# A change to a kernel

A Trainium2 kernel in raw Bass. Each change is traced through the code before it is run; then its result is given, and at the end why.

## The inputs

From the reference program:

~~~python
kernel_name = 'mk_lm_tower_d1_tok_ids1024_r4_ae537c'
~~~

The reference program's inputs, by name, type and shape:

~~~text
x: int32 [2, 2048]
L0_tok_emb_table: float32 [64, 179]
L0_tok_proj_w: float32 [77, 2112]
L0_tok_proj_b: float32 [77]
L0_tok_window: float32 [64]
L0_attn_Wq: float32 [256, 256]
L0_attn_bq: float32 [256]
L0_attn_Wk: float32 [256, 256]
L0_attn_bk: float32 [256]
L0_attn_Wv: float32 [256, 256]
L0_attn_bv: float32 [256]
L0_ffn_router_w: float32 [256, 8]
L0_ffn_router_b: float32 [8]
L0_ffn_w1: float32 [8, 256, 512]
L0_ffn_b1: float32 [8, 512]
L0_ffn_w2: float32 [8, 512, 256]
L0_ffn_b2: float32 [8, 256]
~~~

## The kernel

This version passes the check below. Parts that the changes do not touch are left out, as marked.

~~~python
from contextlib import ExitStack
import numpy as np
import concourse.bass as bass
from concourse import mybir
ALU = mybir.AluOpType
ACT = mybir.ActivationFunctionType
AX = mybir.AxisListType
F32 = mybir.dt.float32
F16 = mybir.dt.float16
BF16 = mybir.dt.bfloat16
I32 = mybir.dt.int32
P = 128
B, L = 2, 2048
TOK = B * L
V, NF, FR = 64, 33, 33
H, DE = 256, 179
DS = H - DE
NFP = 17
KZ = V + FR + 1
GRP, NG = 512, TOK // 512
NT = TOK // P
TPG = GRP // P
WCTX = 2
WIN = GRP + 2 * WCTX
KEYS = P + 2 * WCTX
EVEN = KZ - 2
HW = WIN // 2
OW = H + 8 + 1
E, FF = 8, 512
CAP = 1280
ST = CAP // P
HS = ST // 2
HALF = HS * P
CH = HALF // 2
FT = FF // P
STAGES = 10
EXTRA = 384
XB = 3
GB = 4
HALVES = 2 * E
RING = 16
ROW = H + 16
META = E + 1
FAR = 32768.0
CHUNKS = ((0, 2), (2, 2), (4, 2), (6, 1), (7, 1))
TILES_AFTER = {1: (-1, 2), 2: (-1, 3), 4: (-1, 4), 5: (0, 0), 7: (0, 1)}
EPS = 1e-5
DFT_SCALE = 256.0
X_SCALE = 16.0
W_SCALE = 256.0
FRAMES_PER_BANK = 512 // (2 * NFP)
C_DFT = 0
C_IOTA = C_DFT + 4 * NFP
C_PART = C_IOTA + P
C_ID = C_PART + 1
C_TRI = C_ID + P
C_SUM = C_TRI + P
C_ROW97 = C_SUM + (NG // 2) ** 2
C_TOK = C_ROW97 + KZ
C_PREF = C_TOK + NT
C_BASE = C_PREF + E
C_LIM = C_BASE + E
C_DUMP = C_LIM + E
C_PAD = C_DUMP + 2 * NT
NCONST = C_PAD + ST
def wait(eng, sem, value):
    if isinstance(value, int) and value <= 0:
        return
    eng.wait_ge(sem, value)
def build(nc, ids_frames, ids_win, window, emb, proj_w, proj_b, wq, wk, wv, bqk, bv, wr, br,
          w1, b1, w2, b2, consts, frames_of, masks, out):
    with ExitStack() as ctx:
        def sb(name, shape, dt=F32):
            return ctx.enter_context(nc.sbuf_tensor(name, shape, dt))
        def sem(name):
            return ctx.enter_context(nc.semaphore(name))
# ... lines 77 to 82 left out
        before = sb("before", [P, E])
# ... lines 84 to 89 left out
        reg_h = sb("reg_h", [P, NT * OW])
# ... lines 91 to 95 left out
        def carve(region, at, parts, dims, dt=F32, first=0):
            size = {F32: 4, I32: 4, F16: 2, BF16: 2}[dt]
            n = int(np.prod(dims))
            words = (n * size + 3) // 4
            ap = region[first:first + parts, at:at + words]
            if dt != F32:
                ap = ap.bitcast(dt)
            if len(dims) > 1:
                names = [f"d{i}" for i in range(len(dims))]
                ap = ap.rearrange(f"p ({' '.join(names)}) -> p {' '.join(names)}",
                                  **{m: d for m, d in zip(names[1:], dims[1:])})
            return ap
# ... lines 108 to 119 left out
        zall = carve(reg_z, 0, KZ, [NG, WIN])
# ... lines 121 to 130 left out
        mask = carve(reg_a, 0, P, [4, TPG, KEYS])
        used = 4 * TPG * KEYS
        def work(parts, dims, dt=F32):
            nonlocal used
            ap = carve(reg_a, used, parts, dims, dt)
            used += (int(np.prod(dims)) * (2 if dt in (F16, BF16) else 4) + 3) // 4
            return ap
        u = work(KZ, [WIN])
        zq = work(KZ, [GRP])
        gT = work(KZ, [GRP])
        sm = work(P, [TPG, KEYS])
        pr = work(P, [TPG, KEYS])
        zm, zm_odd = (carve(reg_a, used - k * TPG * KEYS, KZ, [2, HW]) for k in (1, 2))
        prT = work(P, [GRP])
        prE = work(2 * WCTX, [TPG, 32])
        ut = work(P, [TPG + 1, KZ])
        yT = work(KZ, [GRP])
        inv_std = work(KZ, [2, WIN])
        sd = work(NG // 2, [2, HW])
        rinv = work(NG // 2, [2, HW])
        bcur = work(KZ, [KZ])
        mx = work(P, [TPG])
        nmx = work(P, [TPG])
        psum_row = work(P, [TPG])
        prec = work(P, [TPG])
        warm = work(P, [2])
        assert used <= 8960
        qT, kT, tvT = (carve(reg_a, 4 * TPG * KEYS + k, P, [2, B, KZ]) for k in (
            WIN + GRP, WIN, WIN + 2 * GRP + 2 * TPG * KEYS))
        cut = 0
        def route(dims, dt=F32):
            nonlocal cut
            ap = carve(reg_r, cut, P, dims, dt)
            cut += int(np.prod(dims))
            return ap
        lg, ex, c1, p2, c2, far, cell = (route([8, E]) for _ in range(7))
        oh = route([2, 8, E])
# ... lines 168 to 181 left out
        ball = sb("ball", [KZ, B, KZ])
# ... lines 183 to 193 left out
        epsr = sb("epsr", [P, 1])
        r16 = sb("r16", [P, NT])
        hout = carve(reg_p, 0, P, [2, TPG, H])
        b2s = carve(reg_p, 0, P, [E, H])
        bank = [ctx.enter_context(nc.psum_tensor(f"bank{i}", [P, 512], F32)) for i in range(8)]
        bank_s = [bank[0], bank[1]]
        ranks = bank[5][:, 0:8 * E]
        slot_rows = nc.dram_tensor("slot_rows", [E * CAP + 2 * TOK, ROW], F32, kind="Internal").ap()
        slot_x = slot_rows.bitcast(F16)
        inv_dram = nc.dram_tensor("inv_rows", [NG, WIN], F32, kind="Internal").ap()
        ld_con_first = sem("ld_con_first")
        ld_con, ld_ids, ld_emb, ld_pw = sem("ld_con"), sem("ld_ids"), sem("ld_emb"), sem("ld_pw")
        ld_proj, ld_zc, ld_mask = sem("ld_proj"), sem("ld_zc"), sem("ld_mask")
# ... lines 207 to 216 left out
        v_done, v_chain, tb_centred, b_done, b_ready = (sem(n) for n in (
            "v_done", "v_chain", "tb_centred", "b_done", "b_ready"))
        tvT_done, tvT_ready, lr_done, tabs_ready = (sem(n) for n in (
            "tvT_done", "tvT_ready", "lr_done", "tabs_ready"))
        z_ready, mz_done, zm_ready, zm_used, sd_ready, rinv_ready, inv_landed, one_landed = (sem(n) for n in (
            "z_ready", "mz_done", "zm_ready", "zm_used", "sd_ready", "rinv_ready", "inv_landed", "one_landed"))
        u_ready, g_done, g_ready, s_done, masked, max_ready, nmax_ready = (sem(n) for n in (
            "u_ready", "g_done", "g_ready", "s_done", "masked", "max_ready", "nmax_ready"))
        exp_done, rec_ready, probs_ready, ut_done, ut_ready, pt_done = (sem(n) for n in (
            "exp_done", "rec_ready", "probs_ready", "ut_done", "ut_ready", "pt_done"))
        prT_ready, mix_done, mix_ready, zq_ready, o_done, hc_ready = (sem(n) for n in (
            "prT_ready", "mix_done", "mix_ready", "zq_ready", "o_done", "hc_ready"))
        stats_ready = sem("stats_ready")
        hout_ready, scaled, pair_hi, stage_free = (sem(n) for n in (
            "hout_ready", "scaled", "pair_hi", "stage_free"))
        var_chain, r_ready, x_hi, x_lo, rows_sent, fill_ready, filled = (sem(n) for n in (
            "var_chain", "r_ready", "x_hi", "x_lo", "rows_sent", "fill_ready", "filled"))
        rt_chain, logits_ready, exps_ready, counts_ready, ranks_done, ranks_read, slots_ready = (sem(n) for n in (
# ... lines 235 to 247 left out
        def chunk_tiles(c):
            first, n = CHUNKS[c]
            return range(TPG * first, TPG * (first + n))
        def ended(g):
            return [c for c, (first, n) in enumerate(CHUNKS) if first + n - 1 == g]
        def chunk_of(n):
            return next(c for c in range(len(CHUNKS)) if n in chunk_tiles(c))
# ... lines 255 to 262 left out
        def load_stage(eng, n):
            src, k = ((w1_v, 2), (w2_v, FT))[n % 2]
            eng.dma_start(stage[n].rearrange("p (k c) -> p k c", k=k), src[:, n // 2, :, :]
                          ).then_inc(ld_stage[n % STAGES], 16)
# ... lines 267 to 270 left out
        def _(sp):
# ... lines 272 to 292 left out
            for n in range(2, STAGES):
                load_stage(sp, n)
            sp.dma_start(mask, masks).then_inc(ld_mask, 16)
            for n in range(STAGES, 2 * E):
                sp.wait_ge(stage_free, n - STAGES + 1)
                load_stage(sp, n)
            sp.dma_start(inv_std[KZ - 1:KZ, :, :], frames_of[FR:FR + 1, 0:2, :]).then_inc(one_landed, 16)
            def send_inverse(half):
                sp.wait_ge(rinv_ready, half + 1)
                sp.dma_start(inv_dram[half * (NG // 2):(half + 1) * (NG // 2), :],
                             rinv.rearrange("p h w -> p (h w)")).then_inc(rows_sent, 16)
                sp.wait_ge(rows_sent, 16 * (half + 1))
            def spread_inverse(g):
                wait(sp, u_ready, 2 * (g - 1))
                wait(sp, inv_landed, 32 * g)
                src = inv_dram[g:g + 1, :]
                sp.dma_start(inv_std[0:EVEN, g % 2, :], src.partition_broadcast(EVEN)).then_inc(inv_landed, 16)
                sp.dma_start(inv_std[EVEN:KZ - 1, g % 2, :], src).then_inc(inv_landed, 16)
            def send_residual(g):
                sp.wait_ge(hout_ready, (g + 1) * TPG)
                sp.dma_start(out[g * TPG:(g + 1) * TPG, :, :].rearrange("t p c -> p t c"),
                             hout[:, g % 2, :, :]).then_inc(hout_sent[g % 2], 16)
            def fill(first):
                sp.wait_ge(fill_ready, 2)
                for e in range(first, first + 2):
                    sp.dma_start(slot_rows[e * CAP:(e + 1) * CAP, :].rearrange("(p t) c -> p t c", p=P),
                                 x2w[:, 0:ST, :]).then_inc(filled, 16)
# ... lines 320 to 391 left out
        def _(act):
            act.wait_ge(t_zero, 3)
            nc.scalar.activation(warm[:, 0:1], sixteen[:, 0:1], ACT.Sqrt)
            def pair_high(n):
                act.wait_ge(ld_stage[n % STAGES], 16 * (n // STAGES + 1))
                nc.scalar.activation(stage[n], stage[n], ACT.Copy, scale=W_SCALE).then_inc(scaled, 1)
                act.wait_ge(scaled, n + 1)
                nc.scalar.activation((w1s, w2s)[n % 2][:, 0, n // 2, :, :].rearrange("p k c -> p (k c)"), stage[n],
                                     ACT.Copy).then_inc(pair_hi, 1)
# ... lines 401 to 405 left out
            nc.scalar.activation(root.rearrange("p f j -> p (f j)"), sq_floor, ACT.Sqrt,
                                 scale=1.0 / DFT_SCALE ** 2).then_inc(root_done, 1)
            pair_high(0)
            pair_high(1)
            act.wait_ge(m_done, 1)
            nc.scalar.activation(mall[:, :, :].rearrange("p b k -> p (b k)"), bank[5][0:KZ, 0:B * KZ],
                                 ACT.Copy).then_inc(m_ready, 1)
            pair_high(2)
            act.wait_ge(q_done, 1)
            nc.scalar.activation(qT[:, :, :, :].rearrange("p j b k -> p (j b k)"), bank[6][:, 0:2 * B * KZ],
                                 ACT.Copy).then_inc(qk_copied, 1)
            act.wait_ge(k_done, 1)
            nc.scalar.activation(kT[:, :, :, :].rearrange("p j b k -> p (j b k)"), bank[7][:, 0:2 * B * KZ],
                                 ACT.Copy).then_inc(qk_copied, 1)
            pair_high(3)
            pair_high(4)
            act.wait_ge(b_done, 1)
            nc.scalar.activation(ball[:, :, :].rearrange("p b k -> p (b k)"), bank[4][0:KZ, 0:B * KZ],
                                 ACT.Copy, scale=H ** -0.5).then_inc(b_ready, 1)
            for half in range(2):
                for n in (range(5, 8), range(8, 12))[half]:
                    pair_high(n)
                act.wait_ge(zm_used, NG // 2 * (half + 1))
                wait(act, rinv_ready, half)
                for hf in range(2):
                    nc.scalar.activation(sd[:, hf, :], bank[2 + hf][0:NG // 2, 0:HW], ACT.Sqrt, scale=1.0 / H,
                                         bias=epsr[0:NG // 2, 0:1]).then_inc(sd_ready, 1)
            nc.scalar.activation(warm[:, 1:2], epsr[:, :], ACT.Exp)
            def copy_g(g):
                act.wait_ge(g_done, g + 1)
                wait(act, s_done, g)
                nc.scalar.activation(gT, bank[4][0:KZ, :], ACT.Copy).then_inc(g_ready, 1)
            def copy_ut(g):
                act.wait_ge(ut_done, g + 1)
                wait(act, mix_done, g)
                nc.scalar.activation(ut[:, 0:TPG, :].rearrange("p t k -> p (t k)"), bank[5][:, 0:TPG * KZ],
                                     ACT.Copy).then_inc(ut_ready, 1)
                nc.scalar.activation(ut[0:2 * WCTX, TPG, :], bank[5][0:2 * WCTX, TPG * KZ:(TPG + 1) * KZ],
                                     ACT.Copy).then_inc(ut_ready, 1)
            def exps(g, t):
                if t == 0:
                    act.wait_ge(nmax_ready, g + 1)
                    wait(act, pt_done, g)
                nc.scalar.activation(pr[:, t, :], sm[:, t, :], ACT.Exp, bias=nmx[:, t:t + 1],
                                     accum_out=psum_row[:, t:t + 1]).then_inc(exp_done, 1)
            def copy_prT(g):
                act.wait_ge(pt_done, g + 1)
                wait(act, mix_done, g)
                nc.scalar.activation(prT, bank[3][:, :], ACT.Copy).then_inc(prT_ready, 1)
                nc.scalar.activation(prE.rearrange("p t q -> p (t q)"), bank[7][0:2 * WCTX, EXTRA:EXTRA + TPG * 32],
                                     ACT.Copy).then_inc(prT_ready, 1)
            def rows_high(c, tiles):
                act.wait_ge(r_ready, c + 1)
                act.wait_ge(filled, 16 * (E + 1))
                for n in tiles:
                    if n >= RING:
                        old = chunk_of(n - RING)
                        act.wait_ge(sent_low[old], 16 * len(chunk_tiles(old)))
                        act.wait_ge(sent_high[old], 16 * len(chunk_tiles(old)))
                    nc.scalar.activation(x2[:, n % RING, 0:H], hc[:, n, 0:H], ACT.Copy,
                                         scale=r16[:, n:n + 1]).then_inc(x_hi, 1)
            def residual_rows(g):
                wait(act, hout_sent[g % 2], 16 * (g // 2))
                for t in range(TPG):
                    n = TPG * g + t
                    act.wait_ge(hc_ready, n + 1)
                    nc.scalar.activation(hout[:, g % 2, t, :], hc[:, n, 0:H], ACT.Identity,
                                         bias=hc[:, n, OW - 1:OW]).then_inc(hout_ready, 1)
            def route_exps(c):
                n = len(chunk_tiles(c))
                act.wait_ge(logits_ready, c + 1)
                nc.scalar.activation(ex[:, 0:n, :], lg[:, 0:n, :], ACT.Exp).then_inc(exps_ready, 1)
            def attend(g):
                more, more2 = g + 1 < NG, g + 2 < NG
                tiles = [n for c in ended(g - 1) for n in chunk_tiles(c)]
                act.wait_ge(mix_done, g + 1)
                wait(act, o_done, TPG * g)
                nc.scalar.activation(yT, bank[2][0:KZ, :], ACT.Copy).then_inc(mix_ready, 1)
                if g:
                    residual_rows(g - 1)
                if more:
                    copy_ut(g + 1)
                if g == 0:
                    act.wait_ge(stage_free, 2 * E)
                for c in ended(g - 1):
                    route_exps(c)
                for t in range(TPG):
                    n = TPG * g + t
                    act.wait_ge(o_done, n + 1)
                    nc.scalar.activation(hc[:, n, :], bank[6 + t % 2][:, 0:OW], ACT.Copy).then_inc(hc_ready, 1)
                    if more and t < 2:
                        exps(g + 1, 2 * t)
                        exps(g + 1, 2 * t + 1)
                    if tiles and t >= 2:
                        rows_high(ended(g - 1)[0], tiles[3 * t - 6:3 * t - 3])
                if more:
                    copy_prT(g + 1)
                if more2:
                    copy_g(g + 2)
                if tiles:
                    rows_high(ended(g - 1)[0], tiles[6:])
            copy_g(0)
            pair_high(12)
            copy_ut(0)
            for t in range(TPG):
                exps(0, t)
            pair_high(13)
# ... lines 513 to 546 left out
        def _(dve):
            chain = {}
            def then(ins, s):
                chain[id(s)] = chain.get(id(s), 0) + 1
                ins.then_inc(s, 1)
                dve.wait_ge(s, chain[id(s)])
# ... lines 553 to 615 left out
            def times_z(g):
                dve.wait_ge(mz_done, g + 1)
                if g >= 2:
                    dve.wait_ge(zm_used, g - 1)
                bk, to = ((0, zm), (6, zm_odd))[g % 2]
                for hf in range(2):
                    nc.vector.tensor_tensor(to[:, hf, :], bank[bk + hf][0:KZ, 0:HW],
                                            zall[:, g, hf * HW:(hf + 1) * HW], ALU.mult).then_inc(zm_ready, 1)
            def invert(half):
                dve.wait_ge(sd_ready, 2 * (half + 1))
                wait(dve, rows_sent, 16 * half)
                nc.vector.reciprocal(rinv.rearrange("p h w -> p (h w)"),
                                     sd.rearrange("p h w -> p (h w)")).then_inc(rinv_ready, 1)
# ... lines 629 to 634 left out
            dve.wait_ge(tvT_done, 1)
            nc.vector.tensor_copy(tvT[:, :, :, :].rearrange("p k b z -> p (k b z)"),
                                  bank[5][:, 0:2 * B * KZ]).then_inc(tvT_ready, 1)
            times_z(6)
            times_z(7)
            def normed(g):
                dve.wait_ge(b_ready, 1)
                wait(dve, ut_done, g)
                nc.vector.tensor_copy(bcur, ball[:, g // (NG // B), :]).then_inc(u_ready, 1)
                dve.wait_ge(one_landed, 16)
                dve.wait_ge(inv_landed, 32 * (g + 1))
                nc.vector.tensor_tensor(u, zall[:, g, :], inv_std[:, g % 2, :], ALU.mult).then_inc(u_ready, 1)
            def scores(g):
                dve.wait_ge(s_done, g + 1)
                wait(dve, exp_done, TPG * g)
                m = mask[:, g % 4, :, :]
                for hf in range(2):
                    nc.vector.tensor_tensor(sm[:, 2 * hf:2 * hf + 2, :],
                                            bank_s[hf][:, 0:2 * KEYS].rearrange("p (t k) -> p t k", t=2),
                                            m[:, 2 * hf:2 * hf + 2, :], ALU.add).then_inc(masked, 1)
                dve.wait_ge(masked, 2 * (g + 1))
                nc.vector.tensor_reduce(mx, sm, AX.X, ALU.max).then_inc(max_ready, 1)
                dve.wait_ge(max_ready, g + 1)
                nc.vector.tensor_scalar(nmx, mx, -1.0, None, ALU.mult).then_inc(nmax_ready, 1)
            def probs(g):
                dve.wait_ge(exp_done, TPG * (g + 1))
                nc.vector.reciprocal(prec, psum_row).then_inc(rec_ready, 1)
                dve.wait_ge(rec_ready, g + 1)
                nc.vector.tensor_tensor(pr, pr, prec.unsqueeze(2).to_broadcast([P, TPG, KEYS]),
                                        ALU.mult).then_inc(probs_ready, 1)
            def queries(g):
                wait(dve, o_done, TPG * g)
                nc.vector.tensor_copy(zq, zall[:, g, WCTX:WCTX + GRP]).then_inc(zq_ready, 1)
            def spreads(g):
                for t in range(TPG):
                    n = TPG * g + t
                    dve.wait_ge(hc_ready, n + 1)
                    nc.vector.bn_stats(stats[:, n, :], hc[:, n, 0:H]).then_inc(stats_ready, 1)
            tt, ts, red = nc.vector.tensor_tensor, nc.vector.tensor_scalar, nc.vector.tensor_reduce
            stt, copy = nc.vector.scalar_tensor_tensor, nc.vector.tensor_copy
            var_steps, rt_steps = [0], [0]
            def var_step(ins):
                ins.then_inc(var_chain, 1)
                var_steps[0] += 1
                return var_steps[0]
            def step(ins):
                ins.then_inc(rt_chain, 1)
                rt_steps[0] += 1
                return rt_steps[0]
            def deviation(c):
                tiles = chunk_tiles(c)
                dve.wait_ge(stats_ready, tiles[-1] + 1)
                at_ = slice(tiles[0], tiles[-1] + 1)
                d, v, hv, r, out_r = gap[:, at_], var2[:, at_], half_v[:, at_], seed[:, at_], r16[:, at_]
                step_ = var_step(tt(d, stats[:, at_, 1], stats[:, at_, 4], ALU.subtract))
                sum_ = var_step(tt(v, stats[:, at_, 2], stats[:, at_, 5], ALU.add))
                dve.wait_ge(var_chain, step_)
                step_ = var_step(stt(d, d, H / 4.0, d, ALU.mult, ALU.mult))
                dve.wait_ge(var_chain, step_)
                step_ = var_step(tt(v, v, d, ALU.add))
                dve.wait_ge(var_chain, step_)
                step_ = var_step(ts(v, v, 1.0 / (H * X_SCALE ** 2), EPS / X_SCALE ** 2, ALU.mult, ALU.add))
                dve.wait_ge(var_chain, step_)
                step_ = var_step(ts(r.bitcast(I32), v.bitcast(I32), -0.5, float(0x5f3759df), ALU.mult, ALU.add))
                for turn in range(3):
                    dve.wait_ge(var_chain, step_)
                    step_ = var_step(tt(hv, r, v, ALU.mult))
                    dve.wait_ge(var_chain, step_)
                    step_ = var_step(stt(hv, hv, -0.5, r, ALU.mult, ALU.mult))
                    dve.wait_ge(var_chain, step_)
                    if turn < 2:
                        step_ = var_step(stt(r, hv, 1.5, r, ALU.add, ALU.mult))
                    else:
                        stt(out_r, hv, 1.5, r, ALU.add, ALU.mult).then_inc(r_ready, 1)
                dve.wait_ge(r_ready, c + 1)
            def over_e(v, n):
                return v[:, 0:n].unsqueeze(2).to_broadcast([P, n, E])
            def over_t(col, n):
                return con[:, col:col + E].unsqueeze(1).to_broadcast([P, n, E])
            def first_choice(c):
                tiles = chunk_tiles(c)
                n, at_ = len(tiles), slice(tiles[0], tiles[-1] + 1)
                l, c_ = lg[:, 0:n, :], c1[:, 0:n, :]
                dve.wait_ge(rt_chain, rt_steps[0]) if rt_steps[0] else None
                done = step(stt(l, hc[:, at_, H:H + E], 1.0 / X_SCALE,
                                r16[:, at_].unsqueeze(2).to_broadcast([P, n, E]), ALU.mult, ALU.mult))
                dve.wait_ge(rt_chain, done)
                done = step(tt(l, l, br_s[:, :].unsqueeze(1).to_broadcast([P, n, E]), ALU.add))
                dve.wait_ge(rt_chain, done)
                done = step(red(vm[:, 0:n], l, AX.X, ALU.max))
                dve.wait_ge(rt_chain, done)
                tt(l, l, over_e(vm, n), ALU.subtract).then_inc(logits_ready, 1)
                dve.wait_ge(logits_ready, c + 1)
                done = step(stt(c_, l, 0.0, over_t(C_PREF, n), ALU.is_ge, ALU.mult))
                dve.wait_ge(rt_chain, done)
                done = step(red(k1[:, 0:n], c_, AX.X, ALU.max))
                dve.wait_ge(rt_chain, done)
                done = step(tt(oh[:, 0, 0:n, :], c_, over_e(k1, n), ALU.is_equal))
                dve.wait_ge(rt_chain, done)
            def second_choice(c):
                tiles = chunk_tiles(c)
                n, at_ = len(tiles), slice(tiles[0], tiles[-1] + 1)
                p_, c_ = p2[:, 0:n, :], c2[:, 0:n, :]
                a, b = oh[:, 0, 0:n, :], oh[:, 1, 0:n, :]
                dve.wait_ge(exps_ready, c + 1)
                done = step(stt(p_, a, -2.0, ex[:, 0:n, :], ALU.mult, ALU.add))
                dve.wait_ge(rt_chain, done)
                m_done_ = step(red(m2_[:, 0:n], p_, AX.X, ALU.max))
                dve.wait_ge(rt_chain, m_done_)
                done = step(tt(c_, p_, over_e(m2_, n), ALU.is_equal))
                dve.wait_ge(rt_chain, done)
                done = step(tt(c_, c_, over_t(C_PREF, n), ALU.mult))
                den_done = step(ts(den[:, 0:n], m2_[:, 0:n], 1.0, X_SCALE * W_SCALE, ALU.add, ALU.mult))
                dve.wait_ge(rt_chain, done)
                done = step(red(k2[:, 0:n], c_, AX.X, ALU.max))
                dve.wait_ge(rt_chain, done)
                done = step(tt(b, c_, over_e(k2, n), ALU.is_equal))
                dve.wait_ge(rt_chain, done)
                tt(counts[:, at_, :], a, b, ALU.add).then_inc(counts_ready, 1)
                done = step(nc.vector.reciprocal(wa[:, 0:n], den[:, 0:n]))
                dve.wait_ge(rt_chain, done)
                done = step(tt(wb[:, 0:n], m2_[:, 0:n], wa[:, 0:n], ALU.mult))
                first = step(tt(both[:, 0, 0:n, :], a, over_e(wa, n), ALU.mult))
                dve.wait_ge(rt_chain, done)
                done = step(tt(both[:, 1, 0:n, :], b, over_e(wb, n), ALU.mult))
                dve.wait_ge(filled, 16 * (E + 1))
                if tiles[0] >= RING:
                    for old in sorted({chunk_of(m - RING) for m in tiles}):
                        dve.wait_ge(sent_low[old], 16 * len(chunk_tiles(old)))
                        dve.wait_ge(sent_high[old], 16 * len(chunk_tiles(old)))
                to = tiles[0] % RING
                step(copy(x2i[:, to:to + n, H], con[:, C_TOK + tiles[0]:C_TOK + tiles[0] + n]))
                dve.wait_ge(rt_chain, done)
                done = step(tt(x2w[:, to:to + n, H + 1:H + META], both[:, 0, 0:n, :], both[:, 1, 0:n, :], ALU.add))
                dve.wait_ge(rt_chain, done)
            def places(c):
                tiles = chunk_tiles(c)
                n, at_ = len(tiles), slice(tiles[0], tiles[-1] + 1)
                rank = ranks[:, 0:n * E].rearrange("p (t e) -> p t e", e=E)
                f, w_ = far[:, 0:n, :], cell[:, 0:n, :]
                dve.wait_ge(ranks_done, c + 1)
                done = step(tt(f, rank, over_t(C_LIM, n), ALU.is_ge))
                dve.wait_ge(rt_chain, done)
                stt(w_, f, FAR, rank, ALU.mult, ALU.add).then_inc(ranks_read, 1)
                dve.wait_ge(ranks_read, c + 1)
                done = step(tt(both[:, :, 0:n, :], oh[:, :, 0:n, :],
                               w_.unsqueeze(1).to_broadcast([P, 2, n, E]), ALU.mult))
                dve.wait_ge(rt_chain, done)
                done = step(red(picked[:, :, 0:n], both[:, :, 0:n, :], AX.X, ALU.add))
                dve.wait_ge(rt_chain, done)
                step(tt(ordered[:, 0, 0:n], picked[:, 0, 0:n], picked[:, 1, 0:n], ALU.min))
                done = step(tt(ordered[:, 1, 0:n], picked[:, 0, 0:n], picked[:, 1, 0:n], ALU.max))
                dve.wait_ge(rt_chain, done)
                dump = con[:, C_DUMP:C_DUMP + 2 * NT].rearrange("p (s t) -> p s t", s=2)
                tt(slots[:, :, at_], ordered[:, :, 0:n], dump[:, :, at_], ALU.min).then_inc(slots_ready, 1)
                dve.wait_ge(slots_ready, c + 1)
                if c + 1 < len(CHUNKS):
                    done = step(red(newly, counts[:, at_, :].rearrange("p t e -> p e t"), AX.X, ALU.add))
                    dve.wait_ge(rt_chain, done)
                    done = step(tt(before[:, :], before[:, :], newly, ALU.add))
                    dve.wait_ge(rt_chain, done)
                    done = step(copy(before_b[:, :], before[:, :]))
                    dve.wait_ge(rt_chain, done)
            def rows_low(c, tiles):
                for n in tiles:
                    dve.wait_ge(x_hi, n + 1)
                    row = x2[:, n % RING, :]
                    stt(row[:, H:2 * H], hc[:, n, 0:H], r16[:, n:n + 1], row[:, 0:H],
                        ALU.mult, ALU.subtract).then_inc(x_lo, 1)
            def attend(g):
                more, more2 = g + 1 < NG, g + 2 < NG
                if more:
                    scores(g + 1)
                if more2:
                    normed(g + 2)
                for c in ended(g - 1):
                    second_choice(c)
                for c in ended(g - 2):
                    rows_low(c, chunk_tiles(c)[4:])
                if more:
                    probs(g + 1)
                spreads(g)
                if more:
                    queries(g + 1)
                for c in ended(g - 1):
                    rows_low(c, chunk_tiles(c)[:4])
                    places(c)
                for c in ended(g):
                    deviation(c)
                    first_choice(c)
            normed(0)
            dve.wait_ge(lr_done, 1)
            for n, dst in enumerate((ta, tb)):
                nc.vector.tensor_copy(dst[:, :, H:H + E],
                                      bank[3][0:KZ, n * B * E:(n + 1) * B * E].rearrange(
                                          "p (b e) -> p b e", b=B)).then_inc(tabs_ready, 1)
            invert(1)
            dve.wait_ge(ld_mask, 16)
            scores(0)
            normed(1)
            queries(0)
            probs(0)
            for g in range(NG):
                attend(g)
            last = len(CHUNKS) - 1
            second_choice(last)
            rows_low(last, chunk_tiles(last)[:2])
            places(last)
            rows_low(last, chunk_tiles(last)[2:])
            dve.wait_ge(ld_b2, 16)
            ts(b2s, b2s, X_SCALE * W_SCALE, None, ALU.mult).then_inc(b2_ready, 1)
            def pair(k, j):
                c, f = j // FT, j % FT
                n = 8 * k + j
                if n == 0:
                    dve.wait_ge(sent_high[last], 16 * len(chunk_tiles(last)))
                if j == 0:
                    wait(dve, y_done, HS * (k - 1))
                dve.wait_ge(gelu_done, n + 1)
                cols = slice(c * CH, (c + 1) * CH)
                ts(hT[:, k % 2, 0, f, cols], gel[:, n % GB, :], X_SCALE, None, ALU.mult).then_inc(hi_ready, 1)
                dve.wait_ge(hi_ready, n + 1)
                stt(hT[:, k % 2, 1, f, cols], gel[:, n % GB, :], X_SCALE, hT[:, k % 2, 0, f, cols],
# ... lines 858 to 870 left out
        def _(pe):
# ... lines 872 to 958 left out
                    at_ = (n * B + b) * E
                    for kt in range(2):
                        last = mm(bank[3][0:KZ, at_:at_ + E], src[:, kt, b, :], wr_s[:, kt, :],
                                  start=(kt == 0), stop=(kt == 1))
            last.then_inc(lr_done, 1)
            def table_times_u(g):
                pe.wait_ge(u_ready, 2 * (g + 1))
                wait(pe, g_ready, g)
                mm(bank[4][0:KZ, :], bcur, u[:, WCTX:WCTX + GRP], start=True, stop=True).then_inc(g_done, 1)
            def scores(g):
                pe.wait_ge(g_ready, g + 1)
                wait(pe, masked, 2 * g)
                for t in range(TPG):
                    last = mm(bank_s[t // 2][:, (t % 2) * KEYS:(t % 2 + 1) * KEYS], gT[:, t * P:(t + 1) * P],
                              u[:, t * P:t * P + KEYS], start=True, stop=True)
                last.then_inc(s_done, 1)
                wait(pe, ut_ready, 2 * g)
                for c in ended(g - 3):
                    pe.wait_ge(ranks_read, c + 1)
                for t in range(TPG):
                    nc.tensor.transpose(bank[5][:, t * KZ:(t + 1) * KZ], u[:, t * P:(t + 1) * P],
                                        ident[0:KZ, 0:KZ])
                nc.tensor.transpose(bank[5][0:2 * WCTX, TPG * KZ:(TPG + 1) * KZ], u[:, GRP:WIN],
                                    ident[0:KZ, 0:KZ]).then_inc(ut_done, 1)
            def turn_probs(g):
                pe.wait_ge(probs_ready, g + 1)
                if g == 0:
                    pe.wait_ge(tabs_ready, 2)
                wait(pe, prT_ready, 2 * g)
                wait(pe, hc_ready, TPG * g)
                for t in range(TPG):
                    nc.tensor.transpose(bank[3][:, t * P:(t + 1) * P], pr[:, t, 0:P], ident)
                    last = nc.tensor.transpose(bank[7][0:2 * WCTX, EXTRA + t * 32:EXTRA + (t + 1) * 32],
                                               pr[P - 32:P, t, P:KEYS], ident[P - 32:P, P - 32:P])
                last.then_inc(pt_done, 1)
            def mix(g):
                pe.wait_ge(prT_ready, 2 * (g + 1))
                pe.wait_ge(ut_ready, 2 * (g + 1))
                wait(pe, mix_ready, g)
                for t in range(TPG):
                    mm(bank[2][0:KZ, t * P:(t + 1) * P], ut[:, t, :], prT[:, t * P:(t + 1) * P],
                       start=True, stop=False)
                    last = mm(bank[2][0:KZ, (t + 1) * P - 32:(t + 1) * P], ut[0:2 * WCTX, t + 1, :],
                              prE[:, t, :], start=False, stop=True)
                last.then_inc(mix_done, 1)
            def residual(g):
                pe.wait_ge(mix_ready, g + 1)
                pe.wait_ge(zq_ready, g + 1)
                ta_b, tb_b = ta[:, g // (NG // B), :], tb[:, g // (NG // B), :]
                for t in range(TPG):
                    wait(pe, hc_ready, TPG * g + t - 1)
                    mm(bank[6 + t % 2][:, 0:OW], zq[:, t * P:(t + 1) * P], ta_b, start=True, stop=False)
                    mm(bank[6 + t % 2][:, 0:OW], yT[:, t * P:(t + 1) * P], tb_b, start=False,
                       stop=True).then_inc(o_done, 1)
            def rank(c):
                tiles = chunk_tiles(c)
                n = len(tiles)
                first, groups = CHUNKS[c]
                pe.wait_ge(counts_ready, c + 1)
                pe.wait_ge(misc_ready, 5)
                pe.wait_ge(ut_ready, 2 * min(first + groups + 2, NG))
                cells = counts[:, tiles[0]:tiles[-1] + 1, :]
                mm(ranks[:, 0:n * E], tri_b[:, :], cells.rearrange("p t e -> p (t e)"), start=True, stop=False)
                if c:
                    mm(ranks[:, 0:n * E].rearrange("p (t e) -> p t e", e=E), ones_b[:, :],
                       before_b[:, :].unsqueeze(1).to_broadcast([P, n, E]), start=False, stop=False)
                for t in range(n - 1):
                    mm(ranks[:, (t + 1) * E:n * E].rearrange("p (t e) -> p t e", e=E), ones_b[:, :],
                       cells[:, t:t + 1, :].to_broadcast([P, n - 1 - t, E]), start=False, stop=False)
                mm(ranks[:, 0:n * E].rearrange("p (t e) -> p t e", e=E), ones_b[0:1, :],
                   base_b[0:1, :].unsqueeze(1).to_broadcast([1, n, E]), start=False, stop=True).then_inc(ranks_done, 1)
            def attend(g):
                more, more2 = g + 1 < NG, g + 2 < NG
                mix(g)
                if more:
                    scores(g + 1)
                residual(g)
                for c in ended(g - 1):
                    rank(c)
                if more:
                    turn_probs(g + 1)
                if more2:
                    table_times_u(g + 2)
            table_times_u(0)
            scores(0)
            turn_probs(0)
            table_times_u(1)
            for g in range(NG):
                attend(g)
            rank(len(CHUNKS) - 1)
            def layer1(k, j):
                e, c, f = k // 2, j // FT, j % FT
                n = 8 * k + j
                if j == 0:
                    pe.wait_ge(landed[k % XB], 32 * (k // XB + 1))
                wait(pe, gelu_done, n - 3)
                for kt in range(2):
                    for wp, xp in ((0, 0), (0, 1), (1, 0)):
# ... lines 1057 to 1076 left out
def constants():
# ... lines 1078 to 1088 left out
    con[:, C_DFT:C_DFT + 4 * NFP] = np.tile(dft.reshape(V, -1), (2, 1))
# ... lines 1090 to 1106 left out
    w = (coord - i0).astype(np.float32)
    z = np.zeros((FR, L), np.float32)
    np.add.at(z, (i0, t), np.float32(1.0) - w)
    np.add.at(z, (i1, t), w)
    frames_of = np.zeros((FR + 1, NG, WIN), np.float32)
    frames_of[FR] = 1.0
    masks = np.full((P, NG // B, TPG, KEYS), -1e30, np.float32)
    for g in range(NG):
        first = (g % (NG // B)) * GRP - WCTX
        for c in range(WIN):
            if 0 <= first + c < L:
                frames_of[:FR, g, c] = z[:, first + c]
    for g in range(NG // B):
# ... lines 1120 to 1125 left out
def kernel(**inputs):
# ... lines 1127 to 1132 left out
    ids_frames = np.ascontiguousarray(
        np.tile(np.stack([padded[:, f * V:f * V + V] for f in range(FR)], 1).reshape(B * FR, V).T, (2, 1)))
# ... lines 1135 to 1141 left out
    con, frames_of, masks = constants()
    arrays = {
        "ids_frames": ids_frames, "ids_win": ids_win, "window": np.tile(a["L0_tok_window"].reshape(V, 1), (2, 1)),
# ... lines 1145 to 1151 left out
    aps = [nc.dram_tensor(name, v.shape, mybir.dt.from_np(v.dtype), kind="ExternalInput").ap()
           for name, v in arrays.items()]
    out = nc.dram_tensor("out", (NT + ST, P, H), F32, kind="ExternalOutput").ap()
# ... lines 1155 to 1158 left out
~~~

## The check

Each version is built for the chip and then run in the instruction-level simulator with its race detector on. The run must end, and the outputs must be finite and agree with the reference within bounds. A version can fail by a data race, a semaphore race, a deadlock, NaN or inf, wrong values, a read of memory that it has not written, or a refusal by the build. The simulator fills memory that was never written with NaN and refuses most reads of bytes that still belong to an earlier tile.

## Change 1, to the kernel above

~~~diff
--- before.py
+++ after.py
@@ -42,7 +42,7 @@
 ROW = H + 16
 META = E + 1
 FAR = 32768.0
-CHUNKS = ((0, 2), (2, 2), (4, 2), (6, 1), (7, 1))
+CHUNKS = ((0, 2), (2, 2), (4, 2), (6, 2))
 TILES_AFTER = {1: (-1, 2), 2: (-1, 3), 4: (-1, 4), 5: (0, 0), 7: (0, 1)}
 EPS = 1e-5
 DFT_SCALE = 256.0
@@ -136,7 +136,7 @@
             used += (int(np.prod(dims)) * (2 if dt in (F16, BF16) else 4) + 3) // 4
             return ap
         u = work(KZ, [WIN])
-        zq = work(KZ, [GRP])
+        zspace = work(KZ, [GRP])
         gT = work(KZ, [GRP])
         sm = work(P, [TPG, KEYS])
         pr = work(P, [TPG, KEYS])
@@ -148,8 +148,6 @@
         inv_std = work(KZ, [2, WIN])
         sd = work(NG // 2, [2, HW])
         rinv = work(NG // 2, [2, HW])
-        bcur = work(KZ, [KZ])
-        mx = work(P, [TPG])
         nmx = work(P, [TPG])
         psum_row = work(P, [TPG])
         prec = work(P, [TPG])
@@ -197,7 +195,7 @@
         b2s = carve(reg_p, 0, P, [E, H])
         bank = [ctx.enter_context(nc.psum_tensor(f"bank{i}", [P, 512], F32)) for i in range(8)]
         bank_s = [bank[0], bank[1]]
-        ranks = bank[5][:, 0:8 * E]
+        ranks = bank[1][:, 2 * KEYS:2 * KEYS + 8 * E]
         slot_rows = nc.dram_tensor("slot_rows", [E * CAP + 2 * TOK, ROW], F32, kind="Internal").ap()
         slot_x = slot_rows.bitcast(F16)
         inv_dram = nc.dram_tensor("inv_rows", [NG, WIN], F32, kind="Internal").ap()
@@ -220,12 +218,12 @@
             "tvT_done", "tvT_ready", "lr_done", "tabs_ready"))
         z_ready, mz_done, zm_ready, zm_used, sd_ready, rinv_ready, inv_landed, one_landed = (sem(n) for n in (
             "z_ready", "mz_done", "zm_ready", "zm_used", "sd_ready", "rinv_ready", "inv_landed", "one_landed"))
-        u_ready, g_done, g_ready, s_done, masked, max_ready, nmax_ready = (sem(n) for n in (
-            "u_ready", "g_done", "g_ready", "s_done", "masked", "max_ready", "nmax_ready"))
+        u_ready, g_done, g_ready, s_done, masked = (sem(n) for n in (
+            "u_ready", "g_done", "g_ready", "s_done", "masked"))
         exp_done, rec_ready, probs_ready, ut_done, ut_ready, pt_done = (sem(n) for n in (
             "exp_done", "rec_ready", "probs_ready", "ut_done", "ut_ready", "pt_done"))
-        prT_ready, mix_done, mix_ready, zq_ready, o_done, hc_ready = (sem(n) for n in (
-            "prT_ready", "mix_done", "mix_ready", "zq_ready", "o_done", "hc_ready"))
+        prT_ready, mix_done, mix_ready, o_done, hc_ready = (sem(n) for n in (
+            "prT_ready", "mix_done", "mix_ready", "o_done", "hc_ready"))
         stats_ready = sem("stats_ready")
         hout_ready, scaled, pair_hi, stage_free = (sem(n) for n in (
             "hout_ready", "scaled", "pair_hi", "stage_free"))
@@ -303,7 +301,7 @@
                              rinv.rearrange("p h w -> p (h w)")).then_inc(rows_sent, 16)
                 sp.wait_ge(rows_sent, 16 * (half + 1))
             def spread_inverse(g):
-                wait(sp, u_ready, 2 * (g - 1))
+                wait(sp, u_ready, g - 1)
                 wait(sp, inv_landed, 32 * g)
                 src = inv_dram[g:g + 1, :]
                 sp.dma_start(inv_std[0:EVEN, g % 2, :], src.partition_broadcast(EVEN)).then_inc(inv_landed, 16)
@@ -421,7 +419,7 @@
             pair_high(4)
             act.wait_ge(b_done, 1)
             nc.scalar.activation(ball[:, :, :].rearrange("p b k -> p (b k)"), bank[4][0:KZ, 0:B * KZ],
-                                 ACT.Copy, scale=H ** -0.5).then_inc(b_ready, 1)
+                                 ACT.Copy, scale=-H ** -0.5).then_inc(b_ready, 1)
             for half in range(2):
                 for n in (range(5, 8), range(8, 12))[half]:
                     pair_high(n)
@@ -444,9 +442,9 @@
                                      ACT.Copy).then_inc(ut_ready, 1)
             def exps(g, t):
                 if t == 0:
-                    act.wait_ge(nmax_ready, g + 1)
                     wait(act, pt_done, g)
-                nc.scalar.activation(pr[:, t, :], sm[:, t, :], ACT.Exp, bias=nmx[:, t:t + 1],
+                act.wait_ge(masked, TPG * g + t + 1)
+                nc.scalar.activation(pr[:, t, :], sm[:, t, :], ACT.Exp, bias=nmx[:, t:t + 1], scale=-1.0,
                                      accum_out=psum_row[:, t:t + 1]).then_inc(exp_done, 1)
             def copy_prT(g):
                 act.wait_ge(pt_done, g + 1)
@@ -477,33 +475,41 @@
                 nc.scalar.activation(ex[:, 0:n, :], lg[:, 0:n, :], ACT.Exp).then_inc(exps_ready, 1)
             def attend(g):
                 more, more2 = g + 1 < NG, g + 2 < NG
-                tiles = [n for c in ended(g - 1) for n in chunk_tiles(c)]
                 act.wait_ge(mix_done, g + 1)
                 wait(act, o_done, TPG * g)
                 nc.scalar.activation(yT, bank[2][0:KZ, :], ACT.Copy).then_inc(mix_ready, 1)
                 if g:
                     residual_rows(g - 1)
-                if more:
-                    copy_ut(g + 1)
-                if g == 0:
-                    act.wait_ge(stage_free, 2 * E)
                 for c in ended(g - 1):
                     route_exps(c)
+                if not more:
+                    for c in ended(g - 2):
+                        rows_high(c, chunk_tiles(c)[6:])
                 for t in range(TPG):
                     n = TPG * g + t
+                    if more and t >= 2:
+                        exps(g + 1, t)
                     act.wait_ge(o_done, n + 1)
                     nc.scalar.activation(hc[:, n, :], bank[6 + t % 2][:, 0:OW], ACT.Copy).then_inc(hc_ready, 1)
                     if more and t < 2:
-                        exps(g + 1, 2 * t)
-                        exps(g + 1, 2 * t + 1)
-                    if tiles and t >= 2:
-                        rows_high(ended(g - 1)[0], tiles[3 * t - 6:3 * t - 3])
+                        exps(g + 1, t)
                 if more:
+                    for c in ended(g - 1):
+                        rows_high(c, chunk_tiles(c)[0:1])
+                    for c in ended(g - 2):
+                        rows_high(c, chunk_tiles(c)[6:7])
+                    copy_ut(g + 1)
+                    for c in ended(g - 1):
+                        rows_high(c, chunk_tiles(c)[1:3])
+                    for c in ended(g - 2):
+                        rows_high(c, chunk_tiles(c)[7:])
                     copy_prT(g + 1)
                 if more2:
                     copy_g(g + 2)
-                if tiles:
-                    rows_high(ended(g - 1)[0], tiles[6:])
+                for c in ended(g - 1):
+                    rows_high(c, chunk_tiles(c)[3:6])
+                if g == 0:
+                    act.wait_ge(stage_free, 2 * E)
             copy_g(0)
             pair_high(12)
             copy_ut(0)
@@ -638,35 +644,26 @@
             times_z(6)
             times_z(7)
             def normed(g):
-                dve.wait_ge(b_ready, 1)
                 wait(dve, ut_done, g)
-                nc.vector.tensor_copy(bcur, ball[:, g // (NG // B), :]).then_inc(u_ready, 1)
                 dve.wait_ge(one_landed, 16)
                 dve.wait_ge(inv_landed, 32 * (g + 1))
                 nc.vector.tensor_tensor(u, zall[:, g, :], inv_std[:, g % 2, :], ALU.mult).then_inc(u_ready, 1)
             def scores(g):
                 dve.wait_ge(s_done, g + 1)
                 wait(dve, exp_done, TPG * g)
-                m = mask[:, g % 4, :, :]
-                for hf in range(2):
-                    nc.vector.tensor_tensor(sm[:, 2 * hf:2 * hf + 2, :],
-                                            bank_s[hf][:, 0:2 * KEYS].rearrange("p (t k) -> p t k", t=2),
-                                            m[:, 2 * hf:2 * hf + 2, :], ALU.add).then_inc(masked, 1)
-                dve.wait_ge(masked, 2 * (g + 1))
-                nc.vector.tensor_reduce(mx, sm, AX.X, ALU.max).then_inc(max_ready, 1)
-                dve.wait_ge(max_ready, g + 1)
-                nc.vector.tensor_scalar(nmx, mx, -1.0, None, ALU.mult).then_inc(nmax_ready, 1)
+                for t in range(TPG):
+                    nc.vector.tensor_tensor_reduce(
+                        out=sm[:, t, :], in0=bank_s[t // 2][:, (t % 2) * KEYS:(t % 2 + 1) * KEYS],
+                        in1=mask[:, g % 4, t, :], scale=1.0, scalar=3e38, op0=ALU.add, op1=ALU.min,
+                        accum_out=nmx[:, t:t + 1]).then_inc(masked, 1)
             def probs(g):
                 dve.wait_ge(exp_done, TPG * (g + 1))
                 nc.vector.reciprocal(prec, psum_row).then_inc(rec_ready, 1)
                 dve.wait_ge(rec_ready, g + 1)
                 nc.vector.tensor_tensor(pr, pr, prec.unsqueeze(2).to_broadcast([P, TPG, KEYS]),
                                         ALU.mult).then_inc(probs_ready, 1)
-            def queries(g):
-                wait(dve, o_done, TPG * g)
-                nc.vector.tensor_copy(zq, zall[:, g, WCTX:WCTX + GRP]).then_inc(zq_ready, 1)
-            def spreads(g):
-                for t in range(TPG):
+            def spreads(g, tiles):
+                for t in tiles:
                     n = TPG * g + t
                     dve.wait_ge(hc_ready, n + 1)
                     nc.vector.bn_stats(stats[:, n, :], hc[:, n, 0:H]).then_inc(stats_ready, 1)
@@ -751,6 +748,11 @@
                 done = step(tt(b, c_, over_e(k2, n), ALU.is_equal))
                 dve.wait_ge(rt_chain, done)
                 tt(counts[:, at_, :], a, b, ALU.add).then_inc(counts_ready, 1)
+            def row_weights(c):
+                tiles = chunk_tiles(c)
+                n = len(tiles)
+                a, b = oh[:, 0, 0:n, :], oh[:, 1, 0:n, :]
+                dve.wait_ge(rt_chain, rt_steps[0])
                 done = step(nc.vector.reciprocal(wa[:, 0:n], den[:, 0:n]))
                 dve.wait_ge(rt_chain, done)
                 done = step(tt(wb[:, 0:n], m2_[:, 0:n], wa[:, 0:n], ALU.mult))
@@ -810,15 +812,17 @@
                 for c in ended(g - 1):
                     second_choice(c)
                 for c in ended(g - 2):
-                    rows_low(c, chunk_tiles(c)[4:])
+                    rows_low(c, chunk_tiles(c)[4:6])
+                spreads(g, range(2))
                 if more:
                     probs(g + 1)
-                spreads(g)
-                if more:
-                    queries(g + 1)
+                spreads(g, range(2, TPG))
                 for c in ended(g - 1):
+                    row_weights(c)
                     rows_low(c, chunk_tiles(c)[:4])
                     places(c)
+                for c in ended(g - 2):
+                    rows_low(c, chunk_tiles(c)[6:])
                 for c in ended(g):
                     deviation(c)
                     first_choice(c)
@@ -832,12 +836,12 @@
             dve.wait_ge(ld_mask, 16)
             scores(0)
             normed(1)
-            queries(0)
             probs(0)
             for g in range(NG):
                 attend(g)
             last = len(CHUNKS) - 1
             second_choice(last)
+            row_weights(last)
             rows_low(last, chunk_tiles(last)[:2])
             places(last)
             rows_low(last, chunk_tiles(last)[2:])
@@ -962,19 +966,21 @@
                                   start=(kt == 0), stop=(kt == 1))
             last.then_inc(lr_done, 1)
             def table_times_u(g):
-                pe.wait_ge(u_ready, 2 * (g + 1))
+                pe.wait_ge(u_ready, g + 1)
+                pe.wait_ge(b_ready, 1)
                 wait(pe, g_ready, g)
-                mm(bank[4][0:KZ, :], bcur, u[:, WCTX:WCTX + GRP], start=True, stop=True).then_inc(g_done, 1)
+                mm(bank[4][0:KZ, :], ball[:, g // (NG // B), :], u[:, WCTX:WCTX + GRP], start=True, stop=True).then_inc(g_done, 1)
             def scores(g):
                 pe.wait_ge(g_ready, g + 1)
-                wait(pe, masked, 2 * g)
+                wait(pe, masked, TPG * g)
+                for c in ended(g - 3):
+                    pe.wait_ge(ranks_read, c + 1)
                 for t in range(TPG):
                     last = mm(bank_s[t // 2][:, (t % 2) * KEYS:(t % 2 + 1) * KEYS], gT[:, t * P:(t + 1) * P],
                               u[:, t * P:t * P + KEYS], start=True, stop=True)
                 last.then_inc(s_done, 1)
+            def turn_u(g):
                 wait(pe, ut_ready, 2 * g)
-                for c in ended(g - 3):
-                    pe.wait_ge(ranks_read, c + 1)
                 for t in range(TPG):
                     nc.tensor.transpose(bank[5][:, t * KZ:(t + 1) * KZ], u[:, t * P:(t + 1) * P],
                                         ident[0:KZ, 0:KZ])
@@ -1003,11 +1009,11 @@
                 last.then_inc(mix_done, 1)
             def residual(g):
                 pe.wait_ge(mix_ready, g + 1)
-                pe.wait_ge(zq_ready, g + 1)
                 ta_b, tb_b = ta[:, g // (NG // B), :], tb[:, g // (NG // B), :]
                 for t in range(TPG):
                     wait(pe, hc_ready, TPG * g + t - 1)
-                    mm(bank[6 + t % 2][:, 0:OW], zq[:, t * P:(t + 1) * P], ta_b, start=True, stop=False)
+                    mm(bank[6 + t % 2][:, 0:OW], zall[:, g, WCTX + t * P:WCTX + (t + 1) * P], ta_b,
+                       start=True, stop=False)
                     mm(bank[6 + t % 2][:, 0:OW], yT[:, t * P:(t + 1) * P], tb_b, start=False,
                        stop=True).then_inc(o_done, 1)
             def rank(c):
@@ -1016,7 +1022,7 @@
                 first, groups = CHUNKS[c]
                 pe.wait_ge(counts_ready, c + 1)
                 pe.wait_ge(misc_ready, 5)
-                pe.wait_ge(ut_ready, 2 * min(first + groups + 2, NG))
+                pe.wait_ge(masked, TPG * min(first + groups + 1, NG))
                 cells = counts[:, tiles[0]:tiles[-1] + 1, :]
                 mm(ranks[:, 0:n * E], tri_b[:, :], cells.rearrange("p t e -> p (t e)"), start=True, stop=False)
                 if c:
@@ -1036,11 +1042,13 @@
                 for c in ended(g - 1):
                     rank(c)
                 if more:
+                    turn_u(g + 1)
                     turn_probs(g + 1)
                 if more2:
                     table_times_u(g + 2)
             table_times_u(0)
             scores(0)
+            turn_u(0)
             turn_probs(0)
             table_times_u(1)
             for g in range(NG):
@@ -1110,7 +1118,7 @@
     np.add.at(z, (i1, t), w)
     frames_of = np.zeros((FR + 1, NG, WIN), np.float32)
     frames_of[FR] = 1.0
-    masks = np.full((P, NG // B, TPG, KEYS), -1e30, np.float32)
+    masks = np.full((P, NG // B, TPG, KEYS), 1e30, np.float32)
     for g in range(NG):
         first = (g % (NG // B)) * GRP - WCTX
         for c in range(WIN):
~~~

### Trace

1. Hunks in order.
- `CHUNKS`: last two one-group chunks merged into `(6, 2)`; four chunks of 8 tiles.
- `zq` renamed `zspace`, same words; `bcur` and `mx` dropped after `rinv`.
- `ranks`: bank 5 columns 0..63 to bank 1 columns 264..327.
- Semaphores `max_ready`, `nmax_ready`, `zq_ready` removed.
- `spread_inverse`: `u_ready` count 2(g-1) to g-1.
- `ball`: scale negated. `exps`: waits `masked` per tile, `scale=-1.0`.
- ACT `attend`: reordered `copy_ut`, `rows_high`, exps, `stage_free` wait.
- DVE: `normed` without the copy; `scores` uses `tensor_tensor_reduce` into `nmx`; `queries` removed; `row_weights` split from `second_choice`; `attend` reordered.
- PE: `table_times_u` reads `ball`; `residual` reads `zall`; `turn_u` split from `scores`; `rank` waits `masked`.
- Masks: -1e30 to +1e30.

2. Do the arena offsets move under the fixed carves? `zspace` keeps its 512 words, so `gT`, `sm`, `pr`, the `zm` carves and the `qT`, `kT`, `tvT` offsets stay. Only buffers after `rinv` shift down, and `used` shrinks below 8960. Closed.

3. Does the sign change hold? The scores are negated by `scale=-H ** -0.5`, the mask adds +1e30, and the minimum over keys goes to `nmx`. Then exp(-sm + min(sm)) equals exp(s - max(s)). The cap `scalar=3e38` does not affect a minimum. Whether the fill of valid mask cells is still right lies partly in left-out `constants`; the printed lines give no contradiction. The instruction has one PSUM and one SBUF input, which the PSUM rule for VectorE allows.

4. Counts of `u_ready`: `normed(g)` now increments once, and `table_times_u(g)` waits g+1. `spread_inverse(g)` waits g-1, so that `normed(g-2)` has finished with slot g%2. Consistent. `masked` rises 4 per group; `exps(g,t)` waits 4g+t+1, and PE `scores(g)` waits 4g. Consistent.

5. Do the removed waits leave a hole? `b_ready` moves from DVE `normed` to PE `pe.wait_ge(b_ready, 1)`, where `ball` is now read. `zq_ready` guarded a copy that no longer exists; `zall` was written before `u` was computed from it, and `u_ready` was waited on by the PE. `nmx` written by DVE is covered per tile by `masked`, and its overwrite by `wait(dve, exp_done, TPG * g)`. All closed.

6. Bank 1 sharing. Is DVE still reading scores columns while PE writes `ranks`? `rank(c)` in `attend(g)`, with first+groups = g, waits `masked` 4(g+1). That covers reads of group g only, whereas `scores(g+1)` has already been issued. The remaining order comes from `counts_ready`, which the in-order DVE increments in `second_choice` after its `scores(g+1)`. VectorE is a strict FIFO per the Trainium skill, so overlap is unlikely, though the wait itself does not cover it. Left as a weak spot.

7. The split of `scores` and `turn_u` changes which PE instruction comes before `rank`. Before: PE `attend(g)` ran `mix(g)`, `scores(g+1)` including the transposes with `ut_done`, `residual(g)`, `rank(c)`. After: `mix(g)`, `scores(g+1)`, `residual(g)`, `rank(c)`, `turn_u(g+1)`, `turn_probs(g+1)`. So `ut_done` for group g+1 now comes behind `rank`. Who waits on it?

8. DVE `attend(g)` runs `scores(g+1)`, then `normed(g+2)`, then `second_choice(c)` for c in `ended(g-1)`. `normed(g+2)` begins with `wait(dve, ut_done, g)`, called with g+2. `turn_u(0)` gives 1, and `turn_u(g+1)` gives g+2. So `normed(g+2)` needs `turn_u(g+1)` from the same trip.

9. Trip g=0. `ended(-1)` is empty. PE: `mix(0)`, `scores(1)`, `residual(0)`, then `turn_u(1)` without a rank. Does `residual(0)` stall? Its t=2 waits `hc_ready` 1 and t=3 waits 2; ACT copies t=0, then does `exps(1,0)` on `masked` 5, which DVE `scores(1)` supplies ahead of `normed(2)`. PE reaches `turn_u(1)`, `ut_done` becomes 2, and `normed(2)` proceeds. ACT's `copy_ut(1)` now follows the tile loop, and `turn_u(1)` needs only `ut_ready` 2 from group 0. The `stage_free` wait at the end of the trip holds nothing needed above. No stall.

10. Trip g=1. `ended(0)` is empty, since chunk 0 covers groups 0 and 1. `turn_u(2)` gives `ut_done` 3, and `normed(3)` proceeds. At the end `ended(1)` = [0] makes DVE run `deviation(0)` and `first_choice(0)`, which give `logits_ready` 1.

11. Trip g=2. `ended(1)` = [0].
- PE: `mix(2)`, `scores(3)`, `residual(2)`, then `rank(0)`: `pe.wait_ge(counts_ready, c + 1)`, that is `counts_ready` >= 1.
- The only increment of `counts_ready` is `tt(counts[:, at_, :], a, b, ALU.add).then_inc(counts_ready, 1)` in `second_choice(0)`.
- DVE: `scores(3)`, then `normed(4)`: `ut_done` >= 4, then `second_choice(0)`.
- `ut_done` stands at 3 after `turn_u(0)`, `turn_u(1)`, `turn_u(2)`. The fourth comes from `turn_u(3)`, which PE issues after `rank(0)`.
PE waits for DVE's `second_choice(0)`, and DVE waits for PE's `turn_u(3)`.

12. Can anything break this cycle? `more2` is 4 < 8, so `normed(4)` does run. Neither wait is skipped: the values 4 and 1 are positive. Each engine takes its own stream in order, and a wait on one stops what follows it. ACT cannot help: after its tile loop it waits at `copy_ut(3)` for `ut_done` 4 as well. In the former order `ut_done` 4 was set by the transposes in `scores(3)`, ahead of `rank(0)`, so the cycle is new.

13. Remaining places, briefly. `row_weights` waits all of `rt_steps` first, so `den` is ready. In ACT, `rows_high` slices [0:1], [1:3], [3:6], then [6:7], [7:] keep tile order across trips. These matter only past the stall.

14. Weighing. The circular wait at trip g=2 does not depend on timing: PE at `rank(0)`, DVE at `normed(4)`, ACT at `copy_ut(3)`. The bank 1 order in step 6 would matter only in `rank`, which never starts. The forecast is that the run stops with the engines waiting on each other. The residual doubt is an earlier build refusal of the new reduce instruction.

Verdict before the run: it deadlocks (chance of passing: 3 in 100).

### Result

The version failed with a data race.

~~~text
RaceCondition: Single-core race (core 0)
WRITE(reg_h) without proper synchronization with prior op READ(reg_h) which is Pool instruction #21, but this WRITE is only synchronized with Pool instructions through #14.
Prior Instruction I-247 :  PL TensorTensor wait:S[pair_hi]>=13 out=[dt.float16@w1s_set+14336:[[16384, 128], [1, 1024]]] in=[dt.float32@reg_h_set:[[8480, 128], [1, 1024]], dt.float16@w1s_set+6144:[[16384, 128], [1, 1024]]] op=AluOpType.subtract  update:S[stage_free]++1
Current Instruction I-1005 : ACT Activation wait:S[o_done]>=1 out=[dt.float32@reg_h_set:[[8480, 128], [1, 265]]] in=[dt.float32@bank6_set:[[512, 128], [1, 265]], 0, 1, 0] func=ActivationFunctionType.Copy  update:S[hc_ready]++1
~~~

## Trying a fix

I-1005, the ACT copy from bank 6 into `hc[:, 0, :]`, writes 265 columns of `reg_h`. I-247, the Pool subtract waiting `pair_hi` >= 13 and raising `stage_free`, still reads 1024 columns at the same start. It is Pool instruction #21; the write is ordered only through #14. The change moved `act.wait_ge(stage_free, 2 * E)` from ahead of the first `hc` copy to the end of ACT's trip 0, so `o_done` >= 1 alone guards that copy. The wait must again precede the tile loop; the new ACT order can stay. Moving it exposes step 11's cycle: `rank(0)` needs `counts_ready` from behind `normed(4)`, which needs `ut_done` 4 from `turn_u(3)` behind `rank(0)`. So `turn_u(g + 1)` must precede `rank(c)`, which no longer shares its bank.

~~~diff
--- before.py
+++ after.py
@@ -483,4 +483,6 @@
                 for c in ended(g - 1):
                     route_exps(c)
+                if g == 0:
+                    act.wait_ge(stage_free, 2 * E)
                 if not more:
                     for c in ended(g - 2):
@@ -509,6 +511,4 @@
                 for c in ended(g - 1):
                     rows_high(c, chunk_tiles(c)[3:6])
-                if g == 0:
-                    act.wait_ge(stage_free, 2 * E)
             copy_g(0)
             pair_high(12)
@@ -1040,8 +1040,9 @@
                     scores(g + 1)
                 residual(g)
+                if more:
+                    turn_u(g + 1)
                 for c in ended(g - 1):
                     rank(c)
                 if more:
-                    turn_u(g + 1)
                     turn_probs(g + 1)
                 if more2:
~~~

All 16 Pool releases now precede the first `hc` write. In trip 2, `turn_u(3)` needs only `ut_ready` 6, supplied by `copy_ut(2)` in ACT's trip 1; it raises `ut_done` to 4 before `rank(0)`, so `normed(4)` and `second_choice(0)` can proceed. Bank 1 stays ordered through `counts_ready`, raised behind the DVE score reads. The remaining risk is a hidden fault in left-out senders, masks or tail code that the merged chunk or the new reduction meets; the printed counts agree, so a pass is likelier. Chance of passing: 77 in 100.

The patched version passed the check.

The run confirms that the patched version passes; it was not run on a chip. The patch cures the race, since `stage_free` counts the reads themselves. The Pool code is left out: the message shows this for one of the 16 releases, and for the others it rests on the pass. It gives up overlap of the first `hc` copies with the last splits, and the later place of that wait. `rank(c)` now follows the transposes of `turn_u(g + 1)`. No run tested that third hunk alone, so its need rests on the trace. `rank` keeps its low `masked` count, which `counts_ready` backs.

## Why change 1 failed

The deciding rule comes from the message and the code: a write over reused words must be ordered after the last reads of those words, here by a wait for the count that the readers raise. Before the change, `act.wait_ge(stage_free, 2 * E)` stood ahead of the tile loop, so all 16 stages were finished first. The carve lines of `hc` are not printed; the message shows the overlap.

The circular wait has its own rule: where two engines run in order, they must not each wait for something that the other issues behind its own wait. Such a wait in one direction alone is no cycle. Formerly the transposes that raise `ut_done` stood in `scores(g + 1)`, ahead of `rank(c)`.

A chip could be harmed by the race: the Trainium skill's architecture page says that engines run independently and that unsynced access to the same memory is a real hazard, so the low half of a weight could be built from `hc` data. That was not run.

The trace in hindsight. Step 9 went wrong. It says "The `stage_free` wait at the end of the trip holds nothing needed above". It asked whether the moved wait could stall, not what it had protected. Step 5 listed removed waits and passed over this moved one. The printed code showed the place: the wait stood before the first `hc` writes and the diff put it after them. `reg_h` has `NT * OW` words, exactly the size of `hc`.

The circular wait of steps 11 and 12 recounts correctly. It lies at trip 2, behind the race at trip 0, so no run showed it. Step 14 thus ranked a later fault first. The patched version reorders those PE calls as well, and its pass does not tell the two cures apart. No run shows that step 6's weak `masked` wait failed, and the patched version passed with it in place.

To carry over. When a wait moves later on its engine, list every read and write it now follows instead of precedes, and ask which accesses to the same words its semaphore counts, here the Pool reads of staging words that `hc` reuses. Do this before looking for deadlocks in later trips.
